# A change to a kernel

A Trainium2 kernel in raw Bass. Each change is traced through the code before it is run; then its result is given, and at the end why.

## The inputs

From the reference program:

~~~python
kernel_name = 'mk_perceiver_d1_seqx_r2_522e7c'
~~~

The reference program's inputs, by name, type and shape:

~~~text
x: float32 [1, 256, 512]
ctx_1024: float32 [1, 25088, 512]
L0_xattn_Wq: float32 [512, 512]
L0_xattn_Wk: float32 [512, 512]
L0_xattn_Wv: float32 [512, 512]
L0_xattn_gq: float32 [32]
L0_xattn_bq: float32 [32]
L0_xattn_gk: float32 [32]
L0_xattn_bk: float32 [32]
L0_xattn_Wp: float32 [512, 512]
L0_xattn_bp: float32 [512]
L0_attn_qkv_w: float32 [512, 1536]
L0_attn_qkv_b: float32 [1536]
L0_attn_out_w: float32 [512, 512]
L0_attn_out_b: float32 [512]
L0_ffn_ln_g: float32 [512]
L0_ffn_ln_b: float32 [512]
L0_ffn_router_w: float32 [512, 8]
L0_ffn_up_W: float32 [8, 512, 2048]
L0_ffn_up_b: float32 [8, 2048]
L0_ffn_down_W: float32 [8, 2048, 512]
L0_ffn_down_b: float32 [8, 512]
L0_ffn_spec0_W: float32 [2, 2048, 2048]
L0_ffn_spec0_b: float32 [2, 2048]
L0_ffn_ln0_g: float32 [2, 2048]
L0_ffn_ln0_b: float32 [2, 2048]
L0_ffn_spec1a_W: float32 [2, 2048, 1024]
L0_ffn_spec1a_b: float32 [2, 1024]
L0_ffn_spec1b_W: float32 [2, 1024, 2048]
L0_ffn_spec1b_b: float32 [2, 2048]
L0_ffn_ln1_g: float32 [2, 2048]
L0_ffn_ln1_b: float32 [2, 2048]
L0_ffn_spec2_W: float32 [2, 2048, 2048]
L0_ffn_spec2_b: float32 [2, 2048]
~~~

## The kernel

This version passes the check below. Parts that the changes do not touch are left out, as marked.

~~~python
from contextlib import ExitStack
import concourse.bass as bass
from concourse import mybir
TOK, C, H, D = 256, 512, 16, 32
NK = 25088
P = 128
TT, CT = TOK // P, C // P
KT = NK // P
HG = P // D
DR = D - 1
CR = H * DR
# ... lines 12 to 18 stand in the diff
RAW = 2
LAYERS = [
    ("up0", "gelu", 4, "xn", "h1", 0),
# ... lines 22 to 33 left out
OUT_TILES = {"up0": 16, "up1": 16, "up2": 16, "up3": 16, "spec0": 16, "spec1a": 8, "spec1b": 16,
# ... lines 35 to 37 left out
NORM_OUT = {"spec0": "h2", "spec1b": "h1"}
# ... lines 39 to 52 left out
CHUNKS = {n: layer_chunks(n, kt) for n, _, kt, *_ in LAYERS}
# ... lines 54 to 68 left out
COLS, BIAS_COLS = {}, 0
# ... lines 70 to 73 left out
BIAS = {"up0": ("up_b", 0), "up1": ("up_b", 1), "up2": ("up_b", 2), "up3": ("up_b", 3),
        "spec0": ("spec0_b", 0), "spec1a": ("spec1a_b", 0), "spec1b": ("spec1b_b", 0),
        "spec2": ("spec2_b", 0)}
# ... lines 77 to 83 stand in the diff
            return scope.enter_context(nc.sbuf_tensor(name, shape, dt))
        def ps(name, shape, scope):
            return scope.enter_context(nc.psum_tensor(name, shape, f32))
        def sem(name):
            return life.enter_context(nc.semaphore(name))
        named = {}
        def once(name):
            if name not in named:
                named[name] = sem(name)
            return named[name]
# ... lines 94 to 97 left out
        basis = sb("basis", [P, HG * DR], f32, setup)
        head_vecs = sb("head_vecs", [P, 4, D], f32, setup)
        x_t = sb("x_t", [P, CT, TOK], f32, setup)
# ... lines 101 to 107 stand in the diff
        w_hi, w_lo = [], []
        for i in range(WR):
            if i == WR // 2:
                late_slots = ExitStack()
                qkv_w = sb("qkv_w", [P, CT, 3 * C], f32, late_slots)
                wp = sb("wp", [P, CT, C], f32, late_slots)
# ... lines 114 to 120 stand in the diff
        neg_half = sb("neg_half", [P, 1])
        stat = sb("stat", [P, 4, 32])
        row_stat = sb("row_stat", [P, TT, 6])
# ... lines 124 to 126 left out
        router_w = sb("router_w", [P, CT, E])
        early = ExitStack()
        rows = sb("bias_rows", [P, 5, C], f32, early)
# ... lines 130 to 136 stand in the diff
        wk_lo = sb("wk_lo", [P, CT, CR], f32r, attn)
        wv_hi = sb("wv_hi", [P, CT, C], f32r, attn)
        wv_lo = sb("wv_lo", [P, CT, C], f32r, attn)
        q_hi = sb("q_hi", [P, NG, TOK], f32r, attn)
        q_lo = sb("q_lo", [P, NG, TOK], f32r, attn)
        k_c = sb("k_centred", [P, H, DR], f32, attn)
        k_sq = sb("k_sq", [P, H, DR], f32, attn)
# ... lines 144 to 158 stand in the diff
        qkv = sb("qkv", [P, TT, 3 * C], f32, mid)
        qk_t = sb("qk_t", [P, 2, NG, TOK], f32, mid)
        first_scores = sb("first_scores", [P, HG, NG, P], f32, mid)
        later_scores = sb("later_scores", [P, HG, NG, P], f32, mid)
        mid_t = sb("mid_t", [P, CT, TOK], f32, mid)
# ... lines 164 to 170 stand in the diff
        early.close()
        psum_m = ExitStack()
        mid_ps = ps("mid_ps", [P, 8, 512], psum_m)
        psum_m.close()
        cross_bank, x1_bank, key_sum_bank = (2, 3), ((4, 5), (6, 7)), (4, 5)
# ... lines 176 to 186 left out
        hid["xn"] = (sb("xn_hi", [P, CT, TOK], f32r, ffn), sb("xn_lo", [P, CT, TOK], f32r, ffn))
# ... lines 188 to 199 left out
        ffn.close()
        def as_rows(t):
# ... lines 202 to 209 stand in the diff
        k_kept = sem("k_kept")
        k_var_made, k_dev_made = sem("k_var_made"), sem("k_dev_made")
        k_normed = sem("k_normed")
        k_blocked = sem("k_blocked")
# ... lines 214 to 220 stand in the diff
        f_made = sem("f_made")
        f_read = sem("f_read")
        h_made = sem("h_made")
        pre_added, mean_made = sem("pre_added"), sem("mean_made")
        mean_copied, centred = sem("mean_copied"), sem("centred")
        sq_made, sq_added, var_made = sem("sq_made"), sem("sq_added"), sem("var_made")
        root_step, scaled = sem("root_step"), sem("scaled")
        applied = sem("applied")
        y_made, y_read = sem("y_made"), sem("y_read")
        done = sem("done")
# ... lines 231 to 245 stand in the diff
        def one(t, i):
            return t[:, i] if isinstance(i, int) else t[:, bass.ds(i, 1)].rearrange("p o t -> p (o t)")
# ... lines 248 to 258 left out
        def spread_tiles(name, q, i):
            if name not in APPLY_IN:
                return ()
            per = FT // CHUNKS[name]
# ... lines 263 to 270 left out
        @block.sync
        def _(sp):
# ... lines 273 to 287 stand in the diff
            sp.wait_ge(once("q_parts_made"), 1)
# ... lines 289 to 295 stand in the diff
            def get_keys(it, r):
# ... lines 297 to 310 stand in the diff
                    sp.dma_start(w_raw[i][:], a["w"][bass.ds(it * RAW + i, 1)]
                                 .rearrange("o p n -> (o p) n")).then_inc(w_in[i], 16)
            for i in range(TT):
                sp.wait_ge(y_read, 2 + TT * HALVES * len(DOWNS) - TT + i + 1)
                sp.dma_start(out[:, i], x[:, i]).then_inc(done, 16)
            sp.wait_ge(done, 16 * TT)
        @block.gpsimd
        def _(pool):
            g = nc.gpsimd
            own, count = sem("pool_own"), [0]
            def link(ins):
                count[0] += 1
                ins.then_inc(own, 1)
                pool.wait_ge(own, count[0])
# ... lines 325 to 339 left out
            link(g.affine_select(out=c3, in_=c3, compare_op=ALU.not_equal, fill=float(D) ** -0.5,
                                 base=-DR, pattern=[[-D, HG], [0, DR]], channel_multiplier=1))
# ... lines 342 to 360 stand in the diff
                if not last:
                    low_part(it, r + 1)
                deviation(it, r)
            low_part(0, 0)
# ... lines 365 to 383 stand in the diff
            g.memset(ones[:], 1.0).then_inc(once("mid_consts"), 1)
            def half_deviations(tag, first, n):
# ... lines 386 to 392 left out
            g.tensor_tensor(x[:], x[:], repeat(rows[:, 1], TT), ALU.add).then_inc(once("x1_offset"), 1)
# ... lines 394 to 398 left out
                .then_inc(once("router_consts"), 1)
            half_deviations("x2", 4, 2)
# ... lines 401 to 437 stand in the diff
                s.activation(w_hi[i][:], w_raw[i % RAW][:], ACT.Copy).then_inc(w_hi_made, 1)
            high(0, 0, 0, 0)
            high(0, 0, 0, 1)
            for i in range(TT):
                act.wait_ge(once("x1n_turned"), i + 1)
                s.activation(mid_t[:, 2:4, i * P:(i + 1) * P],
                             mid_ps[:, x1_bank[i][1], 0:2 * P].rearrange("p (c t) -> p c t", c=2),
                             ACT.Copy).then_inc(once("x1_t_high"), 1)
            def exponential(i, which):
                act.wait_ge(once("qk_min_made"), 2 * i + (1 if which == K else 2))
                part = qk_min[:, i, which * C:(which + 1) * C]
                s.activation(part, part, ACT.Exp).then_inc(once("qk_exp"), 1)
            def copy_turned(i, which):
                act.wait_ge(once("qk_turned"), 2 * i + (1 if which == K else 2))
                s.activation(qk_t[:, which, :, i * P:(i + 1) * P],
                             mid_ps[:, turned_bank[i, which]].rearrange("p (g t) -> p g t", g=NG),
                             ACT.Copy).then_inc(once("qk_t_made"), 1)
# ... lines 455 to 464 left out
            s.activation(mid_t[:, :, 0:P], mid_ps[:, first_values_bank].rearrange("p (c t) -> p c t", c=CT),
                         ACT.Copy).then_inc(once("first_values_t"), 1)
            act.wait_ge(once("old_scores"), 1)
            for h in (3, 2, 0, 1):
                s.activation(first_scores[:, h], mid_ps[:, old_bank[h]].rearrange("p (g t) -> p g t", g=NG),
                             ACT.Copy).then_inc(once("old_copied"), 1)
            for j in range(2):
                act.wait_ge(once("later_values"), j + 1)
                s.activation(mid_t[:, 2 * j:2 * j + 2, P:TOK],
                             mid_ps[:, later_values_bank[j], 0:TOK].rearrange("p (c t) -> p c t", c=2),
                             ACT.Copy).then_inc(once("later_values_t"), 1)
            high(0, 0, 0, 3)
            act.sem_inc(f_read, 4)
            act.wait_ge(once("bias_cols_in"), 16)
            def column(key, half, q, per_q, more):
                first, per = COLS[key]
# ... lines 481 to 505 left out
            for half in range(HALVES):
                for name, kind, kt, src, dst, e in LAYERS:
                    per = OUT_TILES[name] // CHUNKS[name]
# ... lines 509 to 513 left out
                    for q in quads(act, name, kt):
                        for i in range(4):
                            for n in spread_tiles(name, q, i):
                                apply(half, APPLY_IN[name], n)
                            for j in range(per):
                                n = i * per + j
                                slot = n % 4
# ... lines 521 to 535 left out
                                else:
                                    if name in APPLY_IN:
                                        act.wait_ge(applied, half * (2 * FT) + (q * (4 * per) + n + 1))
# ... lines 539 to 542 left out
                            step, norm = hook(name, q, i)
# ... lines 544 to 546 left out
        def _(dve):
            v = nc.vector
            own, count = sem("dve_own"), [0]
            def link(ins):
                count[0] += 1
                ins.then_inc(own, 1)
                dve.wait_ge(own, count[0])
# ... lines 554 to 570 left out
            def layernorm(dst, src, cen, sqr, eps, tag, meanwhile):
# ... lines 572 to 575 left out
                dve.sem_inc(once(tag + "_read"), 1)
# ... lines 577 to 579 left out
                    .then_inc(once(tag + "_var"), 1)
                meanwhile()
# ... lines 582 to 631 stand in the diff
            dve.wait_ge(once("wv_in"), 16)
            link(v.tensor_copy(wv_hi[:], wv[:]))
# ... lines 634 to 640 stand in the diff
                link(v.tensor_copy(wk_hi[:, c], wk_ps))
                link(v.tensor_tensor(wk_lo[:, c], wk_ps, wk_hi[:, c].bitcast(f32), ALU.subtract))
            dve.sem_inc(once("wk_split"), 1)
# ... lines 644 to 663 left out
            v.tensor_copy(tmp[:, :, D - 1], stat[:, 0, 0:TT * H]).then_inc(once("q_rows_made"), 1)
            dve.wait_ge(once("q_turned"), 1)
            link(v.tensor_copy(q_hi[:], q_turned_in))
            v.tensor_tensor(q_lo[:], q_turned_in, q_hi[:].bitcast(f32), ALU.subtract)\
# ... lines 668 to 687 stand in the diff
                link(v.tensor_tensor(x[:, i], x[:, i], mid_ps[:, cross_bank[i]], ALU.add))
                link(v.bn_stats(row_stat[:, i], x[:, i]))
# ... lines 690 to 705 left out
            def feature(i, which):
                n = 3 * i + (1 if which == K else 2)
                part = slice(which * C, (which + 1) * C)
# ... lines 709 to 804 left out
            def low_tile(half, q, per_q, name, dst, n):
                dve.wait_ge(f_read, at(half, TILES_HALF, q, per_q, FILL_BASE[name] + n + 1 + 4))
                hi, lo = (one(t, q * per_q + n) for t in hid[dst])
# ... lines 808 to 810 left out
            def low_applied(half, norm, n):
                dve.wait_ge(applied, half * (2 * FT) + FT * NORMS.index(norm) + n + 1)
                hi, lo = (t[:, n] for t in hid[NORM_OUT[norm]])
# ... lines 814 to 816 left out
            def normalisation(half, step, norm):
                k0 = NORMS.index(norm) if norm else 0
                var, root, scratch = moment[:, 1], moment[:, 2], moment[:, 3]
                if step == "mean":
# ... lines 821 to 823 left out
                    for k in range(4):
                        part = pre[:, 4 * k:4 * k + 4]
# ... lines 826 to 853 left out
                if step == "scale":
                    for k in range(4):
                        part = pre[:, 4 * k:4 * k + 4]
# ... lines 857 to 864 left out
            def add_expert(half, name, e, i):
# ... lines 866 to 871 left out
                v.scalar_tensor_tensor(x[:, i], y_ps[:, i], rt[:, 5, i, (E // 2) * half + e:(E // 2) * half + e + 1],
                                       x[:, i], ALU.mult, ALU.add).then_inc(y_read, 1)
            def router_step(name, q, i):
                if (name, q, i) == ("spec1b", 0, 0):
                    dve.wait_ge(once("gates_turned"), 1)
                    v.tensor_copy(gate_t[:], m_ps[0:E, 0, TOK:2 * TOK]).then_inc(once("gate_t_made"), 1)
                if (name, q, i) == ("spec1b", 1, 0):
                    dve.wait_ge(once("x_with_rows"), 1)
                    for t in range(TT):
                        dve.wait_ge(y_made, t + 1)
                        v.tensor_tensor(x[:, t], x[:, t], y_ps[:, t], ALU.add).then_inc(y_read, 1)
            for half in range(HALVES):
                for name, kind, kt, src, dst, e in LAYERS:
                    per = OUT_TILES[name] // CHUNKS[name]
# ... lines 886 to 910 left out
        def _(pe):
            t = nc.tensor
            def turn_rows(dst, src_rows, made, turned):
                for i in range(TT):
                    pe.wait_ge(once(made), i + 1)
                    for c in range(CT):
                        ins = t.transpose(dst(c, i), src_rows[:, i, c * P:(c + 1) * P], ident[:])
                    ins.then_inc(once(turned), 1)
            pe.wait_ge(once("consts"), 1)
            pe.wait_ge(once("wk_in"), 16)
            for c in range(CT):
                for b in range(CT):
# ... lines 923 to 929 stand in the diff
                for c in range(CT):
                    ins = t.matmul(kv_ps[:, i], x_t[:, c, i * P:(i + 1) * P], wq[:, c],
                                   start=(c == 0), stop=(c == CT - 1))
            ins.then_inc(once("q_made"), 1)
            def project(it, r, which, c, n):
                hi, lo = ((wk_hi, wk_lo), (wv_hi, wv_lo))[which]
                left, right = ((ctx_hi, hi), (ctx_lo, hi), (ctx_hi, lo))[n]
                n_out = (CR, C)[which]
                ins = t.matmul(kv_ps[:, which, 0:n_out], left[r % 2][:, c], right[:, c],
# ... lines 939 to 994 stand in the diff
                    ins = t.transpose(q_turned_in[:, grp, i * P:(i + 1) * P],
                                      big[1][:, i, grp * P:(grp + 1) * P], ident[:])
# ... lines 997 to 1027 stand in the diff
            turn_rows(lambda c, i: mid_ps[:, x1_bank[i][c // 2], c % 2 * P:(c % 2 + 1) * P], xn, "x1n_made",
                      "x1n_turned")
            def piece(i, which):
# ... lines 1031 to 1049 left out
            def lin_scores(banks, keys, queries, made):
                for grp in range(NG):
                    for h in range(HG):
                        own = slice(D * h, D * h + D)
# ... lines 1054 to 1057 left out
            def lin_values(dst, grp, keys, scores, start, stop):
                for h in range(HG):
                    first = 2 * C + P * grp + D * h
# ... lines 1061 to 1073 left out
            pe.sem_inc(w_used, 2)
# ... lines 1075 to 1142 left out
            for half in range(HALVES):
                for name, kind, kt, src, dst, e in LAYERS:
                    s_hi, s_lo = hid[src]
                    per = OUT_TILES[name] // CHUNKS[name]
# ... lines 1147 to 1152 left out
                    for q in quads(pe, name, kt):
                        for i in range(4):
                            pe.wait_ge(w_lo_made, at(half, CHUNKS_HALF, q, 4, CHUNK_BASE[name] + i + 1))
                            if kind == "down":
                                hi, lo = (w[i][:].rearrange("p (f n) -> p f n", f=4) for w in (w_hi, w_lo))
# ... lines 1158 to 1170 left out
                            for j in range(per):
                                n = i * per + j
                                slot = n % 4
# ... lines 1174 to 1208 left out
    for half in range(HALVES):
# ... lines 1210 to 1245 left out
~~~

## The check

Each version is built for the chip and then run in the instruction-level simulator with its race detector on. The run must end, and the outputs must be finite and agree with the reference within bounds. A version can fail by a data race, a semaphore race, a deadlock, NaN or inf, wrong values, a read of memory that it has not written, or a refusal by the build. The simulator fills memory that was never written with NaN and refuses most reads of bytes that still belong to an earlier tile. The race detector takes semaphore waits and drains, with what follows from them, as order. Queue order serves between TensorE's matmuls and transposes, except in the row-tile case below; on another engine it does not order a compute instruction's write after an earlier compute instruction's read, whatever the distance. It also counts as data races, when nothing orders them, two engines on one PSUM bank and 32-partition quadrant, reads included; two matmuls from different row tiles of one tiling mode into one bank and quadrant; and two Pool instructions in which different Q7 cores both read or both write the same 16 partitions, the cores being counted from each operand's start partition. A wait on an engine's compute instruction covers its earlier compute instructions. Most reads of SBUF or PSUM bytes last written under another tensor's name are refused, padding included.

## Change 1, to the kernel above

~~~diff
--- before.py
+++ after.py
@@ -12,7 +12,7 @@
 NG = H // HG
 F, E, HALVES = 2048, 8, 2
 FT = F // P
-UNROLL = 4
+UNIT = 3
 Q, K, V = 0, 1, 2
 CHUNK = 2048
 WR = 4
@@ -77,7 +77,7 @@
 def perceiver_block(nc, a, out, NKT=KT):
     f32, f32r = mybir.dt.float32, mybir.dt.float32r
     ALU, ACT, AX = mybir.AluOpType, mybir.ActivationFunctionType, mybir.AxisListType.X
-    nq = (NKT - 4) // UNROLL
+    last_unit = (NKT - 1) // UNIT
     life = ExitStack()
     with life:
         def sb(name, shape, dt=f32, scope=life):
@@ -101,7 +101,7 @@
         big = [sb(f"setup_big{i}", [P, TT, C], f32, setup) for i in range(2)]
         setup.close()
         first_slots = ExitStack()
-        early_probs = [sb(f"even_probs{i}", [P, HG, 2, TOK], f32, first_slots) for i in range(2)]
+        probs = [sb(f"probs{i}", [P, 6, 2, TOK], f32, first_slots) for i in range(2)]
         k_blocks = [sb(f"k_blocks{i}", [P, HG, C // HG], f32, first_slots) for i in range(2)]
         k_rows = [sb(f"k_rows{i}", [P, HG, C // HG], f32, first_slots) for i in range(2)]
         first_slots.close()
@@ -114,7 +114,13 @@
                 late_slots.close()
             w_hi.append(sb(f"w_hi{i}", [P, CHUNK], f32r))
             w_lo.append(sb(f"w_lo{i}", [P, CHUNK], f32r))
-        w_raw = [sb(f"w_raw{i}", [P, CHUNK]) for i in range(RAW)]
+        w_raw = [sb("w_raw0", [P, CHUNK])]
+        lent = ExitStack()
+        kt_hi, kt_lo = [sb("kt_hi2", [P, NG, P], f32r, lent)], [sb("kt_lo2", [P, NG, P], f32r, lent)]
+        v_sb = [sb(f"v_sb{i}", [P, C], f32, lent) for i in (4, 5)]
+        lent.close()
+        w_raw.append(sb("w_raw1", [P, CHUNK]))
+        o_sum = sb("o_sum", [P, NG, TOK])
         x = sb("x_rows", [P, TT, C])
         xn = sb("x_norm", [P, TT, C])
         ident = sb("ident", [P, P])
@@ -130,7 +136,7 @@
         out_w = sb("out_w", [P, CT, C], f32, early)
         lnv = sb("ln_rows", [P, 2, C], f32, early)
         attn = ExitStack()
-        raw = [sb(f"ctx_raw{i}", [P, CT, P], f32, attn) for i in range(4)]
+        raw = [sb(f"ctx_raw{i}", [P, CT, P], f32, attn) for i in range(3)]
         ctx_hi = [sb(f"ctx_hi{i}", [P, CT, P], f32r, attn) for i in range(2)]
         ctx_lo = [sb(f"ctx_lo{i}", [P, CT, P], f32r, attn) for i in range(2)]
         wk_hi = sb("wk_hi", [P, CT, CR], f32r, attn)
@@ -144,15 +150,13 @@
         k_var = sb("k_var", [P, 3, H], f32, attn)
         k_eps = sb("k_eps", [P, 1], f32, attn)
         k_n = sb("k_n", [P, H, D], f32, attn)
-        kt_hi = [sb(f"kt_hi{i}", [P, NG, P], f32r, attn) for i in range(2)]
-        kt_lo = [sb(f"kt_lo{i}", [P, NG, P], f32r, attn) for i in range(2)]
-        v_sb = [sb(f"v_sb{i}", [P, C], f32, attn) for i in range(4)]
-        probs = [early_probs, [sb(f"odd_probs{i}", [P, HG, 2, TOK], f32, attn) for i in range(2)]]
-        zeros = probs[1][1][:, 0].rearrange("p j t -> p (j t)")
+        kt_hi = [sb(f"kt_hi{i}", [P, NG, P], f32r, attn) for i in range(2)] + kt_hi
+        kt_lo = [sb(f"kt_lo{i}", [P, NG, P], f32r, attn) for i in range(2)] + kt_lo
+        v_sb = [sb(f"v_sb{i}", [P, C], f32, attn) for i in range(4)] + v_sb
+        probs += [sb(f"probs{i}", [P, 6, 2, TOK], f32, attn) for i in (2, 3)]
         psum_a = ExitStack()
-        o_ps = ps("o_ps", [P, NG, TOK], psum_a)
         kv_ps = ps("kv_ps", [P, 2, C], psum_a)
-        s_ps = ps("s_ps", [P, HG, 2, TOK], psum_a)
+        s_ps = ps("s_ps", [P, 6, 2, TOK], psum_a)
         psum_a.close()
         attn.close()
         mid = ExitStack()
@@ -164,7 +168,6 @@
         causal = sb("causal", [P, P], f32, mid)
         ones = sb("ones", [P, P], f32, mid)
         norm = sb("norm", [P, TT, H], f32, mid)
-        o_t = sb("o_t", [P, NG, TOK], f32, mid)
         qk_min = sb("qk_min", [P, TT, 2 * C], f32, mid)
         qk_new = sb("qk_new", [P, TT, 2 * C], f32, mid)
         mid.close()
@@ -202,8 +205,10 @@
             return t.rearrange("p a b -> p (a b)").rearrange("p (t c) -> p t c", t=TT)
         nx_t, nx = pre[:, 0:CT], as_rows(pre[:, 8:12])
         q_turned_in = s_ps[:, 0:2].rearrange("p a b t -> p (a b) t")
+        x_turned_in = s_ps[:, 4:6].rearrange("p a b t -> p (a b) t")
+        o_ps = kv_ps[:].rearrange("p a (g t) -> p (a g) t", g=2)
         k_dram = [nc.dram_tensor(f"k_dram{i}", (P, HG, C // HG), f32).ap() for i in range(2)]
-        raw_in = [sem(f"raw_in{i}") for i in range(4)]
+        raw_in = [sem(f"raw_in{i}") for i in range(3)]
         ctx_hi_made, ctx_lo_made = sem("ctx_hi_made"), sem("ctx_lo_made")
         k_made, v_made = sem("k_made"), sem("v_made")
         k_sq_made, k_sum_made = sem("k_sq_made"), sem("k_sum_made")
@@ -214,7 +219,9 @@
         k_put = [sem(f"k_put{i}") for i in range(2)]
         k_moved = [sem(f"k_moved{i}") for i in range(2)]
         kt_hi_made, kt_lo_made = sem("kt_hi_made"), sem("kt_lo_made")
-        s_made, probs_made, av_made = sem("s_made"), sem("probs_made"), sem("av_made")
+        s_begun, s_made, probs_made = sem("s_begun"), sem("s_made"), sem("probs_made")
+        attended_first, attended_low, attended_high = sem("attended_first"), sem("attended_low"), sem("attended_high")
+        summed_low, summed_high = sem("summed_low"), sem("summed_high")
         v_copied = sem("v_copied")
         w_in = [sem(f"w_in{i}") for i in range(RAW)]
         w_hi_made, w_lo_made, w_used = sem("w_hi_made"), sem("w_lo_made"), sem("w_used")
@@ -231,15 +238,16 @@
         def wait(eng, s, v):
             if not isinstance(v, int) or v > 0:
                 eng.wait_ge(s, v)
-        def n_of(it, r, per=1, more=0):
-            if isinstance(it, int):
-                return per * (4 * it + r) + more
-            return it * (4 * per) + (per * r + more)
+        def times(it, per, more):
+            return per * it + more if isinstance(it, int) else it * per + more
+        def tile_of(it, r, more=0):
+            return times(it, 2 * UNIT, r + more)
+        def unit_of(it, u, more=0):
+            return times(it, 2, u + more)
+        def runs_of(it, u, more=0):
+            return times(it, 8, 4 * u - 2 + more)
         def moved(it, r, per=1):
-            more = 16 * per * (r // 2 + 1)
-            return 32 * per * it + more if isinstance(it, int) else it * (32 * per) + more
-        def is_first(it, r, t):
-            return isinstance(it, int) and 4 * it + r == t
+            return times(it, 48 * per, 16 * per * (r // 2 + 1))
         def at(half, per_half, q, per_q, more):
             v = half * per_half + more
             return v if isinstance(q, int) and q == 0 else v + q * per_q
@@ -273,15 +281,14 @@
             for name, dst in (("x", x), ("wq", wq), ("wk", wk), ("wv", wv), ("head_vecs", head_vecs)):
                 sp.dma_start(dst[:], a[name]).then_inc(once(name + "_in"), 16)
             def load_ctx(it, r):
-                wait(sp, ctx_lo_made, n_of(it, r, 1, -3))
-                t = n_of(it, r)
+                wait(sp, ctx_lo_made, tile_of(it, r, -2))
+                t = tile_of(it, r)
                 tile = a["ctx"][t] if isinstance(t, int) else \
                     a["ctx"][bass.ds(t, 1)].rearrange("o p n -> (o p) n")
-                sp.dma_start(raw[r][:].rearrange("p a b -> p (a b)"), tile).then_inc(raw_in[r], 16)
-            for r in range(4):
+                sp.dma_start(raw[r % 3][:].rearrange("p a b -> p (a b)"), tile).then_inc(raw_in[r % 3], 16)
+            for r in range(3):
                 load_ctx(0, r)
-            for i in range(RAW):
-                sp.dma_start(w_raw[i][:], a["w"][i]).then_inc(w_in[i], 16)
+            sp.dma_start(w_raw[0][:], a["w"][0]).then_inc(w_in[0], 16)
             for name, dst in (("bias_rows", rows), ("out_w", out_w), ("ln_rows", lnv),
                               ("router_w", router_w), ("down_b", down_b), ("bias_cols", vec)):
                 sp.dma_start(dst[:], a[name]).then_inc(once(name + "_in"), 16)
@@ -289,7 +296,7 @@
             for name, dst in (("wp", wp), ("qkv_w", qkv_w)):
                 sp.dma_start(dst[:], a[name]).then_inc(once(name + "_in"), 16)
             def put_keys(it, r):
-                sp.wait_ge(k_blocked, n_of(it, r, 1, 1))
+                sp.wait_ge(k_blocked, tile_of(it, r, 1))
                 for b in range(HG):
                     sp.dma_start(k_dram[r % 2][:, b].rearrange("(q d) n -> d q n", q=HG),
                                  k_blocks[r % 2][b * D:(b + 1) * D]).then_inc(k_put[r % 2], 16)
@@ -297,14 +304,18 @@
                 sp.wait_ge(k_put[r % 2], moved(it, r, HG))
                 sp.dma_start(k_rows[r % 2][:], k_dram[r % 2])\
                     .then_inc(k_moved[r % 2], 16)
-            with sp.Fori(1, NKT // 4) as it:
-                for r in range(4):
-                    put_keys(it, r - 4)
-                    load_ctx(it, r)
-                    get_keys(it, r - 4)
-            for r in range(4):
-                put_keys(NKT // 4 - 1, r)
-                get_keys(NKT // 4 - 1, r)
+            def step(it, r, more=True):
+                put_keys(it, r)
+                if more:
+                    load_ctx(it, r + 3)
+                get_keys(it, r)
+            with sp.Fori(0, NKT // 6) as it:
+                for r in range(6):
+                    step(it, r)
+            for r in range(NKT // 6 * 6, NKT):
+                step(0, r, more=(r + 3 < NKT))
+            sp.wait_ge(attended_high, last_unit + 1)
+            sp.dma_start(w_raw[1][:], a["w"][1]).then_inc(w_in[1], 16)
             with sp.Fori(1, HALVES * CHUNKS_HALF // RAW) as it:
                 for i in range(RAW):
                     sp.wait_ge(w_lo_made, it * RAW + (i - RAW + 1))
@@ -342,19 +353,18 @@
             g.affine_select(out=c3, in_=c3, compare_op=ALU.not_equal, fill=1.0 - SPREAD, base=0,
                             pattern=[[-D, HG], [-1, DR]], channel_multiplier=1).then_inc(once("consts"), 1)
             link(g.memset(k_n[:, :, D - 1:D], 1.0))
-            g.memset(zeros, 0.0).then_inc(once("zeros_made"), 1)
             deviations(TT, "x")
             def low_part(it, r):
-                pool.wait_ge(ctx_hi_made, n_of(it, r, 1, 1))
-                wait(pool, v_made, n_of(it, r, 1, -1))
-                g.tensor_tensor(ctx_lo[r % 2][:], raw[r % 4][:], ctx_hi[r % 2][:].bitcast(f32),
+                pool.wait_ge(ctx_hi_made, tile_of(it, r, 1))
+                wait(pool, v_made, tile_of(it, r, -1))
+                g.tensor_tensor(ctx_lo[r % 2][:], raw[r % 3][:], ctx_hi[r % 2][:].bitcast(f32),
                                 ALU.subtract).then_inc(ctx_lo_made, 1)
             def deviation(it, r):
-                pool.wait_ge(k_sum_made, n_of(it, r, 1, 1))
+                pool.wait_ge(k_sum_made, tile_of(it, r, 1))
                 g.tensor_tensor(k_var[:, 1], k_var[:, 0], k_eps[:].to_broadcast([P, H]), ALU.add)\
                     .then_inc(k_var_made, 1)
-                pool.wait_ge(k_var_made, n_of(it, r, 1, 1))
-                wait(pool, k_normed, n_of(it, r))
+                pool.wait_ge(k_var_made, tile_of(it, r, 1))
+                wait(pool, k_normed, tile_of(it, r))
                 g.tensor_tensor(k_var[:, 2], k_var[:, 1], neg_half[:].to_broadcast([P, H]), ALU.pow)\
                     .then_inc(k_dev_made, 1)
             def step(it, r, last=False):
@@ -365,19 +375,18 @@
             low_part(0, 1)
             deviations(TT * H, "q")
             deviation(0, 0)
-            step(0, 1)
-            step(0, 2)
-            step(0, 3)
-            with pool.Fori(0, nq - 1) as it:
-                for r in range(4, 8):
+            for r in range(1, 6):
+                step(0, r)
+            with pool.Fori(1, NKT // 6) as it:
+                for r in range(6):
                     step(it, r)
-            for r in range(4, 8):
-                step(nq - 1, r, last=(r == 7))
+            for r in range(NKT // 6 * 6, NKT):
+                step(0, r, last=(r == NKT - 1))
             pool.wait_ge(once("xn_made"), TT)
             pool.wait_ge(once("bias_rows_in"), 16)
             g.tensor_tensor(x[:], x[:], repeat(rows[:, 0], TT), ALU.add).then_inc(once("x_offset"), 1)
-            pool.wait_ge(once("o_low"), 1)
-            pool.wait_ge(once("o_high"), 1)
+            pool.wait_ge(summed_low, last_unit + 1)
+            pool.wait_ge(summed_high, last_unit + 1)
             link(g.memset(causal[:], 1.0))
             link(g.affine_select(out=causal[:], in_=causal[:], compare_op=ALU.is_ge, fill=0.0, base=0,
                                  pattern=[[1, P]], channel_multiplier=-1))
@@ -401,37 +410,42 @@
         @block.scalar
         def _(act):
             s = nc.scalar
-            def sigmoid(it, r, half):
-                act.wait_ge(s_made, n_of(it, r, 2, half + 1))
-                wait(act, av_made, n_of(it, r, 2, half - 1))
-                s.activation(probs[r % 2][half][:], s_ps[:], ACT.Sigmoid).then_inc(probs_made, 1)
+            def sigmoid(it, u, run):
+                act.wait_ge(s_made, runs_of(it, u, run + 1))
+                if run == 0:
+                    wait(act, attended_first, unit_of(it, u))
+                else:
+                    wait(act, attended_high, unit_of(it, u))
+                s.activation(probs[run][:], s_ps[:], ACT.Sigmoid).then_inc(probs_made, 1)
             def square(it, r):
-                act.wait_ge(k_made, n_of(it, r, 1, 1))
-                wait(act, k_sum_made, n_of(it, r))
+                act.wait_ge(k_made, tile_of(it, r, 1))
+                wait(act, k_sum_made, tile_of(it, r))
                 s.activation(k_sq[:].rearrange("p h d -> p (h d)"), kv_ps[:, 0, 0:CR], ACT.Square,
                              scale=float(D) ** -0.5).then_inc(k_sq_made, 1)
-                wait(act, k_normed, n_of(it, r))
+                wait(act, k_normed, tile_of(it, r))
                 s.activation(k_c[:].rearrange("p h d -> p (h d)"), kv_ps[:, 0, 0:CR], ACT.Copy)\
                     .then_inc(k_kept, 1)
-            def two_tiles(it, r):
-                square(it, r)
-                for half in range(2):
-                    sigmoid(it, r - 2, half)
-                square(it, r + 1)
-                for half in range(2):
-                    sigmoid(it, r - 1, half)
-            square(0, 0)
-            square(0, 1)
-            two_tiles(0, 2)
-            with act.Fori(0, nq) as it:
-                two_tiles(it, 4)
-                two_tiles(it, 6)
-            for half in range(2):
-                sigmoid(nq, 2, half)
-            for half in range(2):
-                sigmoid(nq, 3, half)
-            act.wait_ge(av_made, 2 * (NKT + 1))
-            s.activation(o_t[:, 2:4], o_ps[:, 2:4], ACT.Copy).then_inc(once("o_high"), 1)
+            def unit(it, u):
+                sigmoid(it, u, 0)
+                sigmoid(it, u, 1)
+                square(it, UNIT * u + 1)
+                sigmoid(it, u, 2)
+                square(it, UNIT * u + 2)
+                sigmoid(it, u, 3)
+                square(it, UNIT * u + 3)
+            for r in range(UNIT):
+                square(0, r)
+            act.wait_ge(s_made, 1)
+            s.activation(probs[0][:], s_ps[:], ACT.Sigmoid).then_inc(probs_made, 1)
+            square(0, UNIT)
+            act.wait_ge(s_made, 2)
+            s.activation(probs[1][:, 0:4], s_ps[:, 0:4], ACT.Sigmoid).then_inc(probs_made, 1)
+            with act.Fori(0, (last_unit - 1) // 2) as it:
+                unit(it, 1)
+                unit(it, 2)
+            for run in range(4):
+                sigmoid(0, last_unit, run)
+            act.wait_ge(attended_high, last_unit + 1)
             def high(half, q, base, i):
                 act.wait_ge(w_in[i % RAW], at(half, 8 * CHUNKS_HALF, q, 32, 8 * base + 16 * (i // 2 + 1)))
                 act.wait_ge(w_used, at(half, CHUNKS_HALF, q, 4, base + i + 1))
@@ -582,50 +596,61 @@
                 dve.wait_ge(once(tag + "_dev"), 1)
                 link(v.tensor_tensor(dst, cen, per_row(stat[:, 2, 0:n], w), ALU.mult))
             def high_part(it, r):
-                if isinstance(it, int) and 4 * it + r >= NKT:
+                if isinstance(it, int) and 2 * UNIT * it + r >= NKT:
                     return
-                if isinstance(it, int):
-                    dve.wait_ge(raw_in[r % 4], 16 * (it + r // 4 + 1))
-                else:
-                    dve.wait_ge(raw_in[r % 4], it * 16 + 16 * (r // 4 + 1))
-                wait(dve, v_made, n_of(it, r, 1, -1))
-                v.tensor_copy(ctx_hi[r % 2][:], raw[r % 4][:]).then_inc(ctx_hi_made, 1)
+                dve.wait_ge(raw_in[r % 3], times(it, 32, 16 * (r // 3 + 1)))
+                wait(dve, v_made, tile_of(it, r, -1))
+                v.tensor_copy(ctx_hi[r % 2][:], raw[r % 3][:]).then_inc(ctx_hi_made, 1)
             def split_keys(it, r):
                 dve.wait_ge(k_moved[r % 2], moved(it, r))
-                wait(dve, s_made, n_of(it, r, 2, -2))
-                hi, lo = (k[r % 2][:].rearrange("p g (b k) -> p b g k", b=HG) for k in (kt_hi, kt_lo))
+                if not isinstance(it, int) or r >= UNIT:
+                    u, place = (r - 1) // UNIT, (r - 1) % UNIT
+                    dve.wait_ge(s_made, runs_of(it, u, place + 2))
+                hi, lo = (k[r % 3][:].rearrange("p g (b k) -> p b g k", b=HG) for k in (kt_hi, kt_lo))
                 rows_ = k_rows[r % 2][:].rearrange("p b (g k) -> p b g k", g=NG)
                 v.tensor_copy(hi, rows_).then_inc(kt_hi_made, 1)
-                dve.wait_ge(kt_hi_made, n_of(it, r, 1, 1))
+                dve.wait_ge(kt_hi_made, tile_of(it, r, 1))
                 v.tensor_tensor(lo, rows_, hi.bitcast(f32), ALU.subtract).then_inc(kt_lo_made, 1)
             def copy_values(it, r):
-                dve.wait_ge(v_made, n_of(it, r, 1, 1))
-                wait(dve, av_made, n_of(it, r, 2, -4))
-                v.tensor_copy(v_sb[r % 4][:], kv_ps[:, 1]).then_inc(v_copied, 1)
+                dve.wait_ge(v_made, tile_of(it, r, 1))
+                if not isinstance(it, int) or r >= 2 * UNIT:
+                    dve.wait_ge(attended_high, unit_of(it, (r - 1) // UNIT, 0))
+                v.tensor_copy(v_sb[r % 6][:], kv_ps[:, 1]).then_inc(v_copied, 1)
             def sum_squares(it, r):
-                dve.wait_ge(k_sq_made, n_of(it, r, 1, 1))
+                dve.wait_ge(k_sq_made, tile_of(it, r, 1))
                 v.tensor_reduce(k_var[:, 0], k_sq[:], AX, ALU.add).then_inc(k_sum_made, 1)
             def normalise(it, r):
-                dve.wait_ge(k_kept, n_of(it, r, 1, 1))
-                dve.wait_ge(k_dev_made, n_of(it, r, 1, 1))
-                wait(dve, k_blocked, n_of(it, r))
+                dve.wait_ge(k_kept, tile_of(it, r, 1))
+                dve.wait_ge(k_dev_made, tile_of(it, r, 1))
+                wait(dve, k_blocked, tile_of(it, r))
                 v.tensor_tensor(k_n[:, :, 0:DR], k_c[:], per_row(k_var[:, 2], DR), ALU.mult)\
                     .then_inc(k_normed, 1)
-                dve.wait_ge(k_normed, n_of(it, r, 1, 1))
-                wait(dve, kt_lo_made, n_of(it, r, 1, -1))
+                dve.wait_ge(k_normed, tile_of(it, r, 1))
+                wait(dve, kt_lo_made, tile_of(it, r, -1))
                 v.transpose(k_blocks[r % 2][:].rearrange("p q (g k) -> p q g k", g=NG),
                             k_n[:].rearrange("p (g q) d -> p q g d", g=NG)).then_inc(k_blocked, 1)
-            def two_tiles(it, r):
+            def sum_outputs(it, u, first=False):
+                for half, attended, summed in ((0, attended_low, summed_low), (1, attended_high, summed_high)):
+                    part = slice(2 * half, 2 * half + 2)
+                    dve.wait_ge(attended, unit_of(it, u, 1))
+                    if first:
+                        v.tensor_copy(o_sum[:, part], o_ps[:, part]).then_inc(summed, 1)
+                    else:
+                        dve.wait_ge(summed, unit_of(it, u))
+                        v.tensor_tensor(o_sum[:, part], o_sum[:, part], o_ps[:, part], ALU.add).then_inc(summed, 1)
+            def step(it, r, split=True):
                 high_part(it, r + 1)
                 sum_squares(it, r)
-                split_keys(it, r - 1)
+                copy_values(it, r)
+                if split:
+                    split_keys(it, r - 1)
                 normalise(it, r)
-                copy_values(it, r)
-                high_part(it, r + 2)
-                sum_squares(it, r + 1)
-                split_keys(it, r)
-                normalise(it, r + 1)
-                copy_values(it, r + 1)
+            def unit(it, u, first=False):
+                sum_outputs(it, u - 1, first)
+                split_keys(it, UNIT * u)
+                step(it, UNIT * u + 1, split=False)
+                step(it, UNIT * u + 2)
+                step(it, UNIT * u + 3)
             dve.wait_ge(once("consts"), 1)
             dve.wait_ge(once("x_in"), 16)
             layernorm_rows(xn, x, "x")
@@ -634,7 +659,7 @@
             v.tensor_tensor(wv_lo[:], wv[:], wv_hi[:].bitcast(f32), ALU.subtract)\
                 .then_inc(once("wv_split"), 1)
             dve.wait_ge(once("xn_turned"), TT)
-            v.tensor_copy(x_t[:], o_ps[:]).then_inc(once("x_t_made"), 1)
+            v.tensor_copy(x_t[:], x_turned_in).then_inc(once("x_t_made"), 1)
             dve.wait_ge(once("wk_centred"), 1)
             for c in range(CT):
                 wk_ps = s_ps[:, c].rearrange("p j t -> p (j t)")[:, 0:CR]
@@ -668,20 +693,18 @@
                 .then_inc(once("q_parts_made"), 1)
             normalise(0, 0)
             copy_values(0, 0)
-            high_part(0, 2)
-            sum_squares(0, 1)
-            split_keys(0, 0)
-            normalise(0, 1)
-            copy_values(0, 1)
-            two_tiles(0, 2)
-            with dve.Fori(0, nq - 1) as it:
-                two_tiles(it, 4)
-                two_tiles(it, 6)
-            two_tiles(nq - 1, 4)
-            two_tiles(nq - 1, 6)
-            split_keys(nq, 3)
-            dve.wait_ge(av_made, 2 * (NKT + 1) - 1)
-            v.tensor_copy(o_t[:, 0:2], o_ps[:, 0:2]).then_inc(once("o_low"), 1)
+            for r in range(1, UNIT + 1):
+                step(0, r)
+            unit(0, 1, first=True)
+            unit(0, 2)
+            with dve.Fori(0, (last_unit - 5) // 2) as it:
+                unit(it, 3)
+                unit(it, 4)
+            unit(0, last_unit - 2)
+            unit(0, last_unit - 1)
+            sum_outputs(0, last_unit - 1)
+            split_keys(0, NKT - 1)
+            sum_outputs(0, last_unit)
             dve.wait_ge(once("x_offset"), 1)
             for i in range(TT):
                 dve.wait_ge(once("cross_made"), i + 1)
@@ -923,7 +946,7 @@
                     dst = s_ps[:, c].rearrange("p j t -> p (j t)")[:, b * HG * DR:(b + 1) * HG * DR]
                     ins = t.matmul(dst, wk[:, b, c * P:(c + 1) * P], basis[:], start=True, stop=True)
             ins.then_inc(once("wk_centred"), 1)
-            turn_rows(lambda c, i: o_ps[:, c, i * P:(i + 1) * P], xn, "xn_made", "xn_turned")
+            turn_rows(lambda c, i: x_turned_in[:, c, i * P:(i + 1) * P], xn, "xn_made", "xn_turned")
             pe.wait_ge(once("x_t_made"), 1)
             pe.wait_ge(once("wq_in"), 16)
             for i in range(TT):
@@ -939,56 +962,82 @@
                                start=(c == 0 and n == 0), stop=(c == CT - 1 and n == 2))
                 if c == CT - 1 and n == 2:
                     ins.then_inc((k_made, v_made)[which], 1)
-            def projection(it, r, first, last):
-                for m in range(first, last):
+            def projection(it, r):
+                for m in range(24):
                     if m == 0:
-                        pe.wait_ge(ctx_lo_made, n_of(it, r, 1, 1))
-                        wait(pe, k_kept, n_of(it, r))
+                        pe.wait_ge(ctx_lo_made, tile_of(it, r, 1))
+                        wait(pe, k_kept, tile_of(it, r))
                     if m == 12:
-                        wait(pe, v_copied, n_of(it, r))
+                        wait(pe, v_copied, tile_of(it, r))
                     project(it, r, m // 12, m % 12 // 3, m % 3)
-            def scores(it, r, half):
-                pe.wait_ge(kt_lo_made, n_of(it, r, 1, 1))
-                wait(pe, probs_made, n_of(it, r, 2, half))
-                hi, lo = kt_hi[r % 2], kt_lo[r % 2]
-                for j in range(2):
-                    grp = 2 * half + j
-                    for n, (k, q) in enumerate(((hi, q_hi), (hi, q_lo), (lo, q_hi))):
-                        for h in range(HG):
-                            own = slice(D * h, D * h + D)
-                            ins = t.matmul(s_ps[:, h, j], k[own, grp], q[own, grp],
-                                           start=(n == 0), stop=(n == 2))
+            def slot(k, h):
+                if h < 2:
+                    return (h, k) if k < 2 else (4 + h, 1)
+                return (2 + h, 0) if k == 0 else (h, k - 1)
+            def scores(it, u, run):
+                wait(pe, probs_made, runs_of(it, u, run))
+                for k in range(UNIT):
+                    number = UNIT * run + k
+                    r, grp = UNIT * u - 2 + number // NG, number % NG
+                    if k == 0 or grp == 0:
+                        pe.wait_ge(kt_lo_made, tile_of(it, r, 1))
+                    ins = score_group(r, grp, k, runs_of(it, u, run + 1))
                 ins.then_inc(s_made, 1)
-            def attend(it, r, half):
-                pe.wait_ge(probs_made, n_of(it, r, 2, half + 1))
-                pe.wait_ge(v_copied, n_of(it, r, 1, 1))
-                for j in range(2):
-                    grp = 2 * half + j
+            def score_group(r, grp, k, runs):
+                if k == 2:
+                    pe.wait_ge(s_begun, runs * 2)
+                hi, lo = kt_hi[r % 3], kt_lo[r % 3]
+                for n, (key, q) in enumerate(((hi, q_hi), (hi, q_lo), (lo, q_hi))):
                     for h in range(HG):
-                        first = P * grp + D * h
-                        ins = t.matmul(o_ps[D * h:D * h + D, grp], v_sb[r % 4][:, first:first + D],
-                                       probs[r % 2][half][:, h, j], start=False, stop=False, skip_group_check=True)
-                ins.then_inc(av_made, 1)
-            def two_tiles(it, r, attended=True):
-                projection(it, r, 0, 24)
-                scores(it, r - 2, 0)
-                for tile in (r - 4, r - 3) if attended else ():
-                    for half in range(2):
-                        attend(it, tile, half)
-                scores(it, r - 2, 1)
-                projection(it, r + 1, 0, 12)
-                scores(it, r - 1, 0)
-                projection(it, r + 1, 12, 24)
-                scores(it, r - 1, 1)
-            pe.wait_ge(once("zeros_made"), 1)
+                        own = slice(D * h, D * h + D)
+                        bank, side = slot(k, h)
+                        ins = t.matmul(s_ps[:, bank, side], key[own, grp], q[own, grp],
+                                       start=(n == 0), stop=(n == 2))
+                        if k == 0 and n == 2 and h >= 2:
+                            ins.then_inc(s_begun, 1)
+                return ins
+            def attend(r, grp, number, start=False):
+                for h in range(HG):
+                    first = P * grp + D * h
+                    bank, side = slot(number % UNIT, h)
+                    ins = t.matmul(o_ps[D * h:D * h + D, grp], v_sb[r % 6][:, first:first + D],
+                                   probs[number // UNIT][:, bank, side], start=start, stop=False,
+                                   skip_group_check=True)
+                return ins
+            def attend_unit(it, u):
+                first = UNIT * u - 2
+                pe.wait_ge(probs_made, runs_of(it, u, 4))
+                pe.wait_ge(v_copied, tile_of(it, first, 2 * UNIT))
+                pe.wait_ge(k_kept, tile_of(it, first, 2 * UNIT))
+                for grp in range(3):
+                    ins = attend(first, grp, grp, start=(grp != 1))
+                ins.then_inc(attended_first, 1)
+                for j in (1, 2):
+                    for grp in (0, 1):
+                        ins = attend(first + j, grp, NG * j + grp)
+                ins.then_inc(attended_low, 1)
+                attend(first, 3, 3)
+                for j in (1, 2):
+                    for grp in (2, 3):
+                        ins = attend(first + j, grp, NG * j + grp)
+                ins.then_inc(attended_high, 1)
+            def free_of_outputs(it, u):
+                pe.wait_ge(summed_low, unit_of(it, u, 1))
+                pe.wait_ge(summed_high, unit_of(it, u, 1))
+            def unit(it, u):
+                scores(it, u, 0)
+                attend_unit(it, u - 1)
+                scores(it, u, 1)
+                free_of_outputs(it, u - 1)
+                projection(it, UNIT * u + 1)
+                scores(it, u, 2)
+                projection(it, UNIT * u + 2)
+                scores(it, u, 3)
+                projection(it, UNIT * u + 3)
             pe.wait_ge(once("wk_split"), 1)
-            for i in range(2):
-                ins = t.matmul(o_ps[:, 2 * i:2 * i + 2].rearrange("p g t -> p (g t)"), zeros[:, 0:P],
-                               zeros, start=True, stop=True)
-            ins.then_inc(av_made, 2)
             pe.wait_ge(once("wv_split"), 1)
             pe.wait_ge(once("q_read"), 1)
-            projection(0, 0, 0, 24)
+            projection(0, 0)
             pe.wait_ge(once("q_rows_made"), 1)
             for grp in range(NG):
                 for i in range(TT):
@@ -997,31 +1046,60 @@
             ins.then_inc(once("q_turned"), 1)
             pe.wait_ge(once("q_parts_made"), 1)
             pe.sem_inc(w_used, 2)
-            projection(0, 1, 0, 24)
-            two_tiles(0, 2, attended=False)
-            with pe.Fori(0, nq) as it:
-                two_tiles(it, 4)
-                two_tiles(it, 6)
-            scores(nq, 2, 0)
-            for tile in (0, 1):
-                for half in range(2):
-                    attend(nq, tile, half)
-            scores(nq, 2, 1)
-            scores(nq, 3, 0)
-            for half in range(2):
-                attend(nq, 2, half)
-            scores(nq, 3, 1)
-            for half in range(2):
-                attend(nq, 3, half)
+            projection(0, 1)
+            projection(0, 2)
+            pe.wait_ge(kt_lo_made, 1)
+            for grp in range(3):
+                ins = score_group(0, grp, grp, 1)
+            ins.then_inc(s_made, 1)
+            projection(0, 3)
+            pe.wait_ge(probs_made, 1)
+            pe.sem_inc(s_begun, 2)
+            score_group(0, 3, 1, 2).then_inc(s_made, 1)
+            scores(0, 1, 0)
+            pe.wait_ge(probs_made, 2)
+            pe.wait_ge(v_copied, UNIT + 1)
+            pe.wait_ge(k_kept, UNIT + 1)
+            attend(0, 0, 0, start=True)
+            attend(0, 1, 1).then_inc(attended_low, 1)
+            attend(0, 2, 2, start=True).then_inc(attended_first, 1)
+            attend(0, 3, 4).then_inc(attended_high, 1)
+            scores(0, 1, 1)
+            free_of_outputs(0, 0)
+            projection(0, 4)
+            scores(0, 1, 2)
+            projection(0, 5)
+            scores(0, 1, 3)
+            projection(0, 6)
+            unit(0, 2)
+            with pe.Fori(0, (last_unit - 3) // 2) as it:
+                unit(it, 3)
+                unit(it, 4)
+            first = UNIT * last_unit - 2
+            scores(0, last_unit, 0)
+            attend_unit(0, last_unit - 1)
+            scores(0, last_unit, 1)
+            free_of_outputs(0, last_unit - 1)
+            for run in range(4):
+                pe.wait_ge(probs_made, runs_of(0, last_unit, run + 1))
+                for k in range(UNIT):
+                    number = UNIT * run + k
+                    grp = number % NG
+                    ins = attend(first + number // NG, grp, number, start=(number in (0, 2)))
+                    if number == NG * 2 + 1:
+                        ins.then_inc(attended_low, 1)
+                if run < 2:
+                    scores(0, last_unit, run + 2)
+            ins.then_inc(attended_high, 1)
             def cross(c, i):
-                return t.matmul(mid_ps[:, cross_bank[i]], o_t[:, c, i * P:(i + 1) * P], wp[:, c],
+                return t.matmul(mid_ps[:, cross_bank[i]], o_sum[:, c, i * P:(i + 1) * P], wp[:, c],
                                 start=(c == 0), stop=(c == CT - 1))
             pe.wait_ge(once("wp_in"), 16)
-            pe.wait_ge(once("o_low"), 1)
+            pe.wait_ge(summed_low, last_unit + 1)
             for c in range(2):
                 for i in range(TT):
                     cross(c, i)
-            pe.wait_ge(once("o_high"), 1)
+            pe.wait_ge(summed_high, last_unit + 1)
             for i in range(TT):
                 cross(2, i)
                 cross(3, i).then_inc(once("cross_made"), 1)
~~~

### Trace

1. Hunks in order.
- `UNROLL` becomes `UNIT = 3`; `last_unit = 195 // 3 = 65`.
- `probs` becomes four [P,6,2,TOK] buffers; `kt_hi2`, `kt_lo2`, `v_sb4`, `v_sb5` are lent over `w_raw1`; `o_sum` is new; `raw` has 3 slots.
- PSUM: `kv_ps` banks 0-1, `s_ps` banks 2-7; `o_ps` aliases `kv_ps`; `x_turned_in` is `s_ps[:, 4:6]`.
- New semaphores: `s_begun`, `attended_first/low/high`, `summed_low/high`; `av_made`, `zeros_made`, `o_low`, `o_high` go.
- SP, Pool: six tiles a trip; the `w_raw[1]` load moves after attention.
- ACT, DVE, PE: units of three tiles, four score runs each; DVE sums `o_ps` into `o_sum`; `cross` reads `o_sum`.

2. Space and aliases. `probs0/1` are 12288 B each, plus 8192 for `k_blocks`/`k_rows`: 32768 B, equal to the first two `w_hi`/`w_lo` pairs. `lent` is 2048+2048+4096 = 8192 B, exactly `w_raw1`. In `attn`: `raw` -2048, the three lists `kt_hi`, `kt_lo`, `v_sb` unchanged but for the lent buffers, probs +8192; `o_sum` +4096. Net about +10 KiB on the attention scope; the full total cannot be formed, since allocation lines are left out. PSUM: 2+6 = 8 banks. The `w_raw[1]` load waits `attended_high >= 66`, the last PE attend, which follows every read of `kt_*2` and `v_sb4/5`, and their DVE writes. Closed.

3. Run numbering. The prologue gives `s_made` 1, 2; unit u gives 4u-1..4u+2, matching `runs_of = 4u-2`. ACT: loop of 32 trips covers units 1..64, squares to tile 195, then unit 65's sigmoids. PE: unit 1 inline, unit 2, 31 trips for 3..64, tail. DVE: units 1, 2, 30 trips for 3..62, then 63, 64. SP and Pool: 32 trips of six, tail 192..195. `moved`: tile t uses count t//2+1 on its parity; 48 per trip is three per parity. `raw_in`: 32 per trip, two loads per slot. All agree.

4. Score banks. `slot`: k=0 gives (0,0),(1,0),(4,0),(5,0); k=1 gives (0,1),(1,1),(2,0),(3,0); k=2 gives (4,1),(5,1),(2,1),(3,1). Heads are row tiles. Banks 4, 5 take heads 2, 3 at k=0 and heads 0, 1 at k=2: different row tiles in one bank, which the Trainium skill page "PSUM — Partial Sum Buffer" says software must synchronise. `pe.wait_ge(s_begun, runs * 2)` closes it: two increments per run, on the last k=0 matmuls of heads 2, 3. Prologue: run 1 gives 2; `pe.sem_inc(s_begun, 2)` gives 4; run 3 waits 6. Across runs `wait(pe, probs_made, ...)` orders. The k=2 start clears bits only after k=0 is complete.

5. Could `pe.sem_inc(s_begun, 2)` race a wait? It follows `wait_ge(s_begun, 2)` and `wait_ge(probs_made, 1)`, so both earlier increments have landed; the next wait, 6, needs all six. Unambiguous.

6. Prologue run 2 writes grp 3 at k=1, banks 0-3 only. ACT reads `s_ps[:, 0:4]`, including (0,0),(1,0),(2,1),(3,1) from run 1, all written. `attend(0, 3, 4)` reads `probs[1]` banks 0-3. That write of `probs[1]` and the next, `sigmoid(1, 1)`, are ordered by `attended_high >= 1`. No unwritten byte is read.

7. `probs` reuse. `sigmoid(u, 0)` waits `attended_first >= u`: unit u-1's numbers 0-2, the only readers of `probs[0]`. The others wait `attended_high >= u`. Deadlock? PE `attend_unit(u-1)` comes after `scores(u, 0)` and needs `probs_made >= 4u-2`, `v_copied` and `k_kept >= 3u+1`; ACT issues `square(3u)` straight after `sigmoid(u-1, 3)`, before `sigmoid(u, 0)`. For u=2: `first` = 1, wait 7, tile 6 was projected last. In the prologue the waits are 4, tile 3, squared before the second sigmoid. No cycle.

8. `o_ps` over `kv_ps`. The `k_kept` and `v_copied` waits cover ACT's and DVE's last reads of banks 0, 1. `o_ps` grp 0, 1 lie in bank 0, grp 2, 3 in bank 1. `start=(grp != 1)`: each head clears its own quadrant; grp 1 and `attend(first, 3, 3)` find clear bits and overwrite, later tiles add. Heads are column tiles on separate quadrants. DVE reads bank 0 after `attended_low`, while PE writes only bank 1; bank 1 after `attended_high`. In the prologue `attended_low` follows grp 1, also the last bank 0 write. `free_of_outputs(u-1)` waits `summed_* >= u` before `projection(3u+1)`. In the tail number 9 is the last grp 0/1 write (10, 11 are bank 1), and `free_of_outputs(0, 64)` precedes the starts. `attended_first` stops at 65, the value `sigmoid(65, 0)` needs.

9. The switch from full-array projection to row-tiled scores writes different banks; attends and projections share banks 0-1 but are separated by the waits of step 8.

10. `kt` slots mod 3. `split_keys(r)` overwrites tile r-3. r=3: u=0, place 2, waits 2, tile 0's last run. r=4: waits 4; tile 1 is numbers 0-3, runs 3, 4. r=5: waits 5; tile 2 numbers 4-7. r=6: waits 6. r=195: u=64, waits 258 for tile 192. Deadlock? `split_keys(3u)` needs PE `scores(u-1, 3)`, already issued, and feeds `scores(u, 2)`. `split_keys(3u+1)` sits in `step(3u+2)` behind `copy_values(3u+2)`, needing `projection(3u+2)`, which PE issues without tile 3u+1 keys. `split_keys(3u+2)` waits run 4u+1, satisfied before. In the loop, r=9 offsets keep slots constant modulo 6.

11. `v_sb` mod 6. Tile 6 waits `attended_high >= 1` (tile 0). Tile 7 waits 2, unit 1, tiles 1-3. Tile 195 waits 64, covering tile 189 of unit 63. PE reaches those attends before the projection DVE awaits.

12. SP chain. `load_ctx(t)` waits `ctx_lo_made >= t-2`, tile t-3's Pool read, which waited on `ctx_hi_made`. `load_ctx(r+3)` sits before `get_keys(r)` and needs `low_part(r)`, done before projection r. `high_part(3u+2)` comes after `split_keys(3u)`; its load was issued in SP step 3u-1. `k_rows` and `k_dram` reuse: `put_keys(r)` waits `k_blocked`, whose transpose waited `kt_lo_made >= r-1`, tile r-2's split.

13. Setup. The xn transposes write banks 6, 7, apart from the `wk` banks 2-5. First score writes to 6, 7 follow PE's wait on `x_t_made`. `o_sum` read-after-write is held by `dve.wait_ge(summed, ...)`.

14. Exit. `cross` writes banks 2, 3 (scores) after the tail's `probs_made` waits. `x1_bank` and later banks follow `cross_made`. `summed_high >= 66` precedes `cross(2, i)`, so before later use of banks 0-1. Pool's `mid` writes wait `summed_*` at 66. ACT's `high` overwrites `probs0/1` after `attended_high >= 66`. The lines using banks 0-1 later are left out.

15. Weighing. No printed line shows a fault. The open risks are SBUF growth near 10 KiB and register use in the loops, neither computable. The riskiest new access is PE's attend into banks 0-1, closed by `pe.wait_ge(k_kept, tile_of(it, first, 2 * UNIT))`, the matching `v_copied` wait and `free_of_outputs`. The forecast is a pass.

Verdict before the run: it passes the check (chance of passing: 66 in 100).

### Result

The version passed the check. It also gave the right result on a Trainium2 chip.

## Why change 1 passed

A near version failed with a data race:

~~~text
PsumBankConflict: PSUM bank conflict (core 0): PE WRITE(s_ps) and the earlier PE WRITE(s_ps) both use PSUM bank 2, partitions 0-31, and nothing orders them: the earlier instruction is PE instruction #121 and engine PE is only synchronized with PE instructions through #88. PSUM collision: two Tensor Engine matmuls from different row tiles (stationary operands at SBUF partitions 0 and 64, tiling mode 32x128) write the same PSUM bank quadrant (partitions 0-127 and 0-127) without ordering. The PE array runs different row tiles of one tiling mode concurrently; on trn2 this is NRT error 1004 (PSUM_COLLISION) at 4 or more fp32 columns per matmul and silently wrong sums at 1-2 columns.
[cut]
~~~

From that version to this one (the hunks that bear on the fault; 2 others are left out):

~~~diff
--- before.py
+++ after.py
@@ -220,5 +220,5 @@
         k_moved = [sem(f"k_moved{i}") for i in range(2)]
         kt_hi_made, kt_lo_made = sem("kt_hi_made"), sem("kt_lo_made")
-        s_made, probs_made = sem("s_made"), sem("probs_made")
+        s_begun, s_made, probs_made = sem("s_begun"), sem("s_made"), sem("probs_made")
         attended_first, attended_low, attended_high = sem("attended_first"), sem("attended_low"), sem("attended_high")
         summed_low, summed_high = sem("summed_low"), sem("summed_high")
@@ -971,6 +971,8 @@
                         wait(pe, v_copied, tile_of(it, r))
                     project(it, r, m // 12, m % 12 // 3, m % 3)
-            def slot(n):
-                return n % 6, n // 6
+            def slot(k, h):
+                if h < 2:
+                    return (h, k) if k < 2 else (4 + h, 1)
+                return (2 + h, 0) if k == 0 else (h, k - 1)
             def scores(it, u, run):
                 wait(pe, probs_made, runs_of(it, u, run))
@@ -980,19 +982,23 @@
                     if k == 0 or grp == 0:
                         pe.wait_ge(kt_lo_made, tile_of(it, r, 1))
-                    ins = score_group(r, grp, k)
+                    ins = score_group(r, grp, k, runs_of(it, u, run + 1))
                 ins.then_inc(s_made, 1)
-            def score_group(r, grp, k):
+            def score_group(r, grp, k, runs):
+                if k == 2:
+                    pe.wait_ge(s_begun, runs * 2)
                 hi, lo = kt_hi[r % 3], kt_lo[r % 3]
                 for n, (key, q) in enumerate(((hi, q_hi), (hi, q_lo), (lo, q_hi))):
                     for h in range(HG):
                         own = slice(D * h, D * h + D)
-                        bank, side = slot(HG * k + h)
+                        bank, side = slot(k, h)
                         ins = t.matmul(s_ps[:, bank, side], key[own, grp], q[own, grp],
                                        start=(n == 0), stop=(n == 2))
+                        if k == 0 and n == 2 and h >= 2:
+                            ins.then_inc(s_begun, 1)
                 return ins
             def attend(r, grp, number, start=False):
                 for h in range(HG):
                     first = P * grp + D * h
-                    bank, side = slot(HG * (number % UNIT) + h)
+                    bank, side = slot(number % UNIT, h)
                     ins = t.matmul(o_ps[D * h:D * h + D, grp], v_sb[r % 6][:, first:first + D],
                                    probs[number // UNIT][:, bank, side], start=start, stop=False,
@@ -1045,9 +1051,10 @@
             pe.wait_ge(kt_lo_made, 1)
             for grp in range(3):
-                ins = score_group(0, grp, grp)
+                ins = score_group(0, grp, grp, 1)
             ins.then_inc(s_made, 1)
             projection(0, 3)
             pe.wait_ge(probs_made, 1)
-            score_group(0, 3, 0).then_inc(s_made, 1)
+            pe.sem_inc(s_begun, 2)
+            score_group(0, 3, 1, 2).then_inc(s_made, 1)
             scores(0, 1, 0)
             pe.wait_ge(probs_made, 2)
~~~

The weak place is the score layout. A run packs 12 outputs into the six banks of `s_ps`, and each head is its own row tile (`key[own, grp]` starts at partition 32h). The rule comes from the message, and the Trainium skill page "PSUM — Partial Sum Buffer" agrees: matmuls from different row tiles of one tiling mode must not write one bank and quadrant without ordering between them.

The near version used `return n % 6, n // 6` with n = 4k + h. That sends head 0 of k=0 (n=0) and head 2 of k=1 (n=6) to `s_ps[:, 0]`, which is PSUM bank 2, with no wait between them. This matches the message's bank 2 and partitions 0 and 64, so #121 and the later write are likely that pair.

The new `slot(k, h)` keeps `s_ps` indices 0-3 with one head each. Only indices 4 and 5 are shared: heads 2, 3 at k=0, then heads 0, 1 at k=2. `pe.wait_ge(s_begun, runs * 2)` holds k=2 until both k=0 groups complete. `pe.sem_inc(s_begun, 2)` makes up the count for prologue run 2, which has no k=0. The kernel before the change had `s_ps[:, h, j]`, one bank per head. The new `slot` without that wait was not run.

The trace in hindsight. Step 4 decided it: it listed the twelve slots, found `s_ps` indices 4 and 5 shared between row tiles, and closed them with `pe.wait_ge(s_begun, runs * 2)`. Step 5 closed the `sem_inc`. One count is off: step 3 gives Pool 32 trips of six, but `pool.Fori(1, NKT // 6)` makes 31, with tiles 0 to 5 done before the loop; the tiles covered are the same. Step 15 ranked the attends into banks 0-1 as the riskiest access, while the only failure shown lies in the score banks of step 4. Step 2 could not form the SBUF total, and step 14 rested on left-out lines for `x1_bank` and the later use of banks 0-1. The pass settles the space and register doubts, since the kernel built, and the race detector raised nothing on those banks.

To carry over. When a change repacks row-tiled matmul outputs into PSUM banks, tabulate bank against the stationary operand's start partition for every matmul of one run. Each bank and quadrant that is written from two row tiles of one tiling mode needs ordering between the two matmuls, such as a semaphore wait on the earlier matmul's completion, and the count of such a wait must also hold in the prologue.
